# A change to a kernel

A Trainium2 kernel in raw Bass. Each change is traced through the code before it is run; then its result is given, and at the end why.

## The inputs

From the reference program:

~~~python
kernel_name = 'mk_gnn_resnorm_d4_gnn_r32_0b03c5'
~~~

The reference program's inputs, by name, type and shape:

~~~text
x: float32 [3125, 16]
src: int32 [100000]
dst: int32 [100000]
edge_attr_16: float32 [100000, 16]
edge_attr_2: float32 [100000, 2]
edge_attr_3: float32 [100000, 3]
edge_attr_48: float32 [100000, 48]
L1_gnn_fc0_w1: float32 [48, 48]
L1_gnn_fc0_b1: float32 [48]
L1_gnn_fc0_w2: float32 [48, 320]
L1_gnn_fc0_b2: float32 [320]
L1_gnn_fc1_w1: float32 [48, 48]
L1_gnn_fc1_b1: float32 [48]
L1_gnn_fc1_w2: float32 [48, 320]
L1_gnn_fc1_b2: float32 [320]
L1_gnn_bn0_gs: float32 [16]
L1_gnn_bn0_bs: float32 [16]
L1_gnn_bn0_gv: float32 [4]
L1_gnn_bn1_gs: float32 [16]
L1_gnn_bn1_bs: float32 [16]
L2_gnn_W_enet: float32 [2, 256]
L2_gnn_b_enet: float32 [256]
L2_gnn_W_root: float32 [16, 16]
L2_gnn_bias: float32 [16]
L2_gnn_gamma: float32 [16]
L2_gnn_beta: float32 [16]
L3_gnn_W1: float32 [16, 16]
L3_gnn_b1: float32 [16]
L3_gnn_W2: float32 [16, 16]
L3_gnn_b2: float32 [16]
~~~

## The kernel

This version passes the check below. Parts that the changes do not touch are left out, as marked.

~~~python
from contextlib import ExitStack
import concourse.bass as bass
from concourse import mybir
ALU = mybir.AluOpType
ACT = mybir.ActivationFunctionType
AX = mybir.AxisListType
F32 = mybir.dt.float32
BF16 = mybir.dt.bfloat16
F16 = mybir.dt.float16
I32 = mybir.dt.int32
F32R = mybir.dt.float32r
RMAX = bass.bass_isa.ReduceOp.max
P = 128
N = 3125
E = 100000
D = 16
NB = -(-N // P)
NP_ = NB * P
T = 8
SUP = T * P
NSUP = 98
EP = NSUP * SUP
PAIRS = NSUP // 2
EK = 48
NV = 4
MJ = D + NV
MF = D + 3 * NV
EPS = 1e-5
DUMP = NP_ - 1
NC = 5
NH = NB // NC
CW = NC * P
MP = [2 * (MF + 1), 2 * D]
QUADS = PAIRS // 2
GW = NH * 3 * D
AW = NH * D
ABANK = 512 // AW
BIAS = NB - 1
assert PAIRS % 2 == 1 and NSUP % 2 == 0 and EP >= E and NP_ > N
def repeat(ap, axis, n):
    wide = ap.unsqueeze(axis)
    shape = list(wide.shape)
    shape[axis] = n
    return wide.broadcast_to(shape)
def build(nc, a):
    with ExitStack() as ctx:
        def sb(name, shape, dt=F32):
            return ctx.enter_context(nc.sbuf_tensor(name, shape, dt))
        def sem(name):
            return ctx.enter_context(nc.semaphore(name))
        with nc.sbuf_tensor("big", [P, 2, T, NH * MP[0]], F32R) as big, nc.sbuf_tensor("oh5", [P, 2, T, CW], F32R) as oh5:
            pass
        oht = sb("oht", [P, 2, NC, SUP], BF16)
        mk = sb("mk", [P, 2, T, GW], BF16)
        sb("rest", [P, 2 * T * (NH * MP[0] + CW) - NC * SUP - T * GW])
        dst_i = sb("dst_i", [P, NSUP, T], I32)
        dst_f = sb("dst_f", [P, NSUP, T])
        src_i = sb("src_i", [P, NSUP, T], I32)
        src_f = sb("src_f", [P, NSUP, T])
        src_h = sb("src_h", [P, NSUP, T])
        src_v = sb("src_v", [P, NSUP, T])
        src_n = sb("src_n", [P, NSUP, T])
        rhat = sb("rhat", [P, NSUP, T, 3])
        rn = sb("rn", [P, NSUP, T])
# ... lines 65 to 68 left out
        rsq = xtf[:, 0:NSUP * T * 3]
        iota_f = sb("iota_f", [P, NP_])
        pid_i = sb("pid_i", [P, 1], I32)
        pid_f = sb("pid_f", [P, 1])
        ident = sb("ident", [P, P])
        ones = sb("ones", [P, P])
        zeros = sb("zeros", [P, 512], BF16)
        mask = sb("mask", [P, NB])
# ... lines 77 to 91 left out
        oh_h = sb("oh_h", [P, 2, T, NH])
        eat = sb("eat", [P, 2, SUP])
        ht = sb("ht", [P, 2, SUP])
        idx = sb("idx", [P, 2, T], I32)
        gb = sb("gb", [P, 2, T, 32])
        vb = eat[:, :, 0:SUP // 2].bitcast(F16)
        pid_c = sb("pid_c", [P, NC])
        vprod = sb("vprod", [P, T, NV, 3])
# ... lines 100 to 104 left out
        tabb = sb("tabb", [P, NB, 3, D], BF16)
        w1 = [sb(f"w1_{l}", [P, P]) for l in range(2)]
        b1 = [sb(f"b1_{l}", [EK, 1]) for l in range(2)]
        w2 = [sb(f"w2_{l}", [P, MJ * D]) for l in range(2)]
        par = sb("par", [P, 9, D])
# ... lines 110 to 118 left out
        row_v = accf[:, SUP:SUP + SUP // 2].bitcast(F16)
        row_f = ht[0:NSUP, 0, :]
        row_h = ht[0:NSUP, 1, :]
        t1 = sb("t1", [P, NB, 32])
        t2 = sb("t2", [P, NB, 32])
# ... lines 124 to 138 left out
        ps = ctx.enter_context(nc.psum_tensor("ps", [P, 8, 512], F32))
        psf = ps[:, :, :].rearrange("p b n -> p (b n)")
        TBANK = [0, 1, 2, 3, 4, 6, 7]
# ... lines 142 to 153 left out
        s_str = sem("s_str")
        s_sts = sem("s_sts")
# ... lines 156 to 184 left out
        mk_used = {p: sem(f"mk_used{p}") for p in (3, 4)}
        eat_in = [[sem(f"eat_in{l}_{b}") for b in range(2)] for l in range(2)]
        h_mm = [sem(f"h_mm{l}") for l in range(2)]
        h_act = [sem(f"h_act{l}") for l in range(2)]
        w_mm = [sem(f"w_mm{l}") for l in range(2)]
        p_done = [sem(f"p_done{l}") for l in range(2)]
        r_done = [sem(f"r_done{l}") for l in range(2)]
        q_done = [sem(f"q_done{l}") for l in range(2)]
        m_hi = [sem(f"m_hi{l}") for l in range(2)]
        m_lo = [sem(f"m_lo{l}") for l in range(2)]
        l_done = [sem(f"l_done{l}") for l in range(2)]
        a_abs = [sem(f"a_abs{l}") for l in range(2)]
        a_done = [sem(f"a_done{l}") for l in range(2)]
        o_done = [sem(f"o_done{l}") for l in range(2)]
        sc_mm = [sem(f"sc_mm{l}") for l in range(2)]
        vp_done = sem("vp_done")
        vh_done = sem("vh_done")
        vl_done = sem("vl_done")
        tabs = [nc.dram_tensor(f"table{p}", (NP_, w), F32, kind="Internal").ap()
                for p, w in enumerate([D, MF, D, 3 * D // 2, 3 * D // 2])]
        tabw = [D, MF, D, 3 * D // 2, 3 * D // 2]
        vtab = nc.dram_tensor("vtab", (NSUP, SUP), F16, kind="Internal").ap()
# ... lines 207 to 216 left out
        WIN = {0: 0, 2: 1, 3: 2, 4: 3}
        def load_window(eng, s):
            word = eng.value_load(win[0:1, bass.ds(s, 1)], min_val=0, max_val=(1 << 23) - 1)
            lo = eng.snap(word & 31, min_val=0, max_val=NB - 1)
            hi = eng.snap((word >> 5) & 31, min_val=1, max_val=NB)
            off = eng.snap(word >> 10, min_val=0, max_val=4096)
            return lo, hi, off
        @block.sync
        def _(sp):
# ... lines 226 to 232 left out
            for l in range(2):
                sp.dma_start(w1[l][0:EK, :], a[f"w1_{l}"]).then_inc(s_par, 16)
                sp.dma_start(b1[l][:, :], a[f"b1_{l}"].rearrange("(k o) -> k o", o=1)).then_inc(s_par, 16)
                sp.dma_start(w2[l][0:EK + 1, :], a[f"w2_{l}"]).then_inc(s_par, 16)
            sp.dma_start(wst[0:2 * D, :], a["w_enet"]).then_inc(s_par, 16)
            sp.dma_start(wst[2 * D:3 * D, :], a["b_enet"]).then_inc(s_par, 16)
            sp.dma_start(wst[3 * D:4 * D, :], a["w_root"]).then_inc(s_par, 16)
            sp.dma_start(gw1[:, :], a["gw1"]).then_inc(s_par, 16)
            sp.dma_start(gw2[:, :], a["gw2"]).then_inc(s_par, 16)
            for i, n in enumerate(["gs0", "bs0", "gv0", "gs1", "bs1", "bias", "gamma", "beta", "gb1"]):
                k = a[n].shape[0]
                sp.dma_start(par[:, i, 0:k], a[n].rearrange("(o k) -> o k", o=1).broadcast_to([P, k])).then_inc(s_par, 16)
            sp.dma_start(c2[:, :], a["gb2"].rearrange("(o k) -> o k", o=1).broadcast_to([P, D])).then_inc(s_par, 16)
            sp.wait_ge(s_rowv, 1)
            sp.dma_start(vtab, row_v).then_inc(s_vtab, 16)
            with sp.Fori(0, PAIRS) as i:
                for b in range(2):
                    sp.wait_ge(ea_lo, i * 2 + b + 1)
                    sp.dma_start(ea16[:, b, :, :].rearrange("p t f -> p (t f)"),
                                 e16[bass.ds(i * 2 + b, 1), :, :].rearrange("o p f -> p (o f)")).then_inc(ea_in[b], 16)
            def store_table(p):
                sp.wait_ge(s_tabr, p + 1)
                rows = tab[:, :, 0:tabw[p]] if p < 3 else tabbf
                sp.dma_start(tabs[p].rearrange("(q p) f -> p q f", p=P), rows).then_inc(s_tab, 16)
            def load_idx(p, b, s):
                sp.dma_start(idx[:, b, :], gidxv[p][bass.ds(s, 1), :, :].rearrange("o p t -> p (o t)")).then_inc(idx_in[p][b], 16)
            def load_eat(l, b, s):
                sp.wait_ge(h_mm[l], s * 2 + 1)
                sp.dma_start(eat[0:EK, b, :], a["eat"][bass.ds(s, 1), :, :].rearrange("o k n -> k (o n)")).then_inc(eat_in[l][b], 16)
            for p in range(3):
                store_table(p)
                for b in range(2):
                    if p < 2:
                        load_eat(p, b, b)
                    load_idx(p, b, b)
                with sp.Fori(1, PAIRS) as i:
                    for b in range(2):
                        if p < 2:
                            load_eat(p, b, i * 2 + b)
                        sp.wait_ge(g_in[p][b], i * 16 * T)
                        load_idx(p, b, i * 2 + b)
            def load_vb(p, k, s):
                sp.dma_start(vb[:, k, :], vtab[bass.ds(s, 1), :].broadcast_to([P, SUP])).then_inc(vb_in[p][k], 16)
            def refill(p, i, k):
                sp.wait_ge(g_in[p][k], i * 16 * T)
                load_idx(p, k, i * 4 + 2 * k)
                sp.wait_ge(oht_done[p], (i * 2 + k - 1) * NC)
                load_vb(p, k, i * 4 + 2 * k + 1)
            for p in (3, 4):
                store_table(p)
                for k in range(2):
                    load_vb(p, k, 2 * k + 1)
                    load_idx(p, k, 2 * k)
                with sp.Fori(1, QUADS) as i:
                    for k in range(2):
                        refill(p, i, k)
                refill(p, QUADS, 0)
            sp.wait_ge(s_fin, 1)
            full = N // P
            sp.dma_start(a["out"][0:full * P, :].rearrange("(q p) f -> p q f", p=P), x[:, 0:full, :]).then_inc(s_out, 16)
            sp.dma_start(a["out"][full * P:N, :], x[0:N - full * P, full, :]).then_inc(s_out, 16)
            sp.wait_ge(s_out, 32)
            sp.wait_ge(s_tab, 16 * 5)
        @block.gpsimd
        def _(pool):
            nc.gpsimd.iota(iota_i[:, :], [[1, NP_]], base=0, channel_multiplier=0).then_inc(s_iota, 1)
# ... lines 299 to 308 left out
            def gather(p, b, seen):
                pool.sem_inc(s_zero, 1)
                pool.wait_ge(idx_in[p][b], seen * 16)
                pool.sem_inc(s_zero, 1)
                for t in range(T):
                    nc.gpsimd.indirect_dma_start(
                        out=gb[:, b, t, 0:tabw[p]], out_offset=None, in_=tabs[p],
                        in_offset=bass.IndirectOffsetOnAxis(ap=idx[:, b, t:t + 1], axis=0)).then_inc(g_in[p][b], 16)
            for p in range(3):
                pool.wait_ge(s_tab, 16 * (p + 1))
                with pool.Fori(0, PAIRS) as i:
                    for b in range(2):
                        s = i * 2 + b
                        if p < 2:
                            pool.wait_ge(p_done[p], s * T + 1)
                        else:
                            pool.wait_ge(vp_done, s * 3 + 1)
                        gather(p, b, i + 1)
            for p in (3, 4):
                def gather_pair(i, k):
                    pool.wait_ge(g_used[p], i * 2 + k + 1)
                    gather(p, k, i + 1)
# ... lines 331 to 333 left out
                        gather_pair(i, k)
                gather_pair(QUADS, 0)
        @block.scalar
        def _(act):
            taken = [0]
            def root(out, in_):
                act.wait_ge(s_sqi, taken[0] + 1)
                nc.scalar.activation(out, in_, ACT.Sqrt).then_inc(s_sqo, 1)
                taken[0] += 1
            def node_root():
                root(r1_root[:, :], r1[:, :])
            def stat_root():
                root(sv_root[:, :], sv[:, 0:D])
            root(rn_root, rn[:, :, :].rearrange("p s t -> p (s t)"))
            with act.Fori(0, PAIRS) as i:
                for b in range(2):
                    act.wait_ge(ea_in[b], (i + 1) * 16)
                    act.wait_ge(row_used[0], i * 2 + b + 1)
                    nc.scalar.activation(vals[:, b, :, 0:D], ea16[:, b, :, :], ACT.Copy).then_inc(ea_cp, 1)
            act.wait_ge(s_par, 16 * 21)
            node_root()
            node_root()
            for l in range(2):
                act.sem_inc(a_done[l], 2)
                with act.Fori(0, PAIRS) as i:
                    for b in range(2):
                        s = i * 2 + b
                        def hidden(c):
                            act.wait_ge(h_mm[l], s * 2 + c + 4)
                            if c == 0:
                                act.wait_ge(w_mm[l], s * T + 1)
                            nc.scalar.activation(ht[0:EK, b, c * 512:(c + 1) * 512], ps[0:EK, 5, :], ACT.Relu,
                                                 bias=b1[l][:, 0:1]).then_inc(h_act[l], 1)
                        def source_onehots(g):
                            act.wait_ge(sc_mm[l], s * T + 7 + 4 * g)
                            for t in range(g * 4, g * 4 + 4):
                                nc.scalar.activation(oh5[:, b, t, :], iota_f[:, 0:CW], ACT.Abs,
                                                     bias=src_n[:, bass.ds(s, 1), t]).then_inc(a_abs[l], 1)
                            act.wait_ge(a_abs[l], s * T + g * 4 + 4)
                            nc.scalar.activation(oh5[:, b, g * 4:g * 4 + 4, :], oh5[:, b, g * 4:g * 4 + 4, :].bitcast(F32),
                                                 ACT.Relu, bias=ones[:, 0:1], scale=-1.0).then_inc(a_done[l], 1)
                        hidden(0)
                        source_onehots(0)
                        hidden(1)
                        source_onehots(1)
                stat_root()
                if l == 0:
                    stat_root()
                else:
                    node_root()
            with act.Fori(0, PAIRS) as i:
                for b in range(2):
                    s = i * 2 + b
                    act.wait_ge(vp_done, s * 3 + 7)
                    act.wait_ge(row_used[1], s + 1)
                    nc.scalar.activation(v96[:, b, :, 0, :], v48[:, b, :, :], ACT.Copy).then_inc(vh_done, 1)
            stat_root()
            node_root()
            for k in range(2):
                act.wait_ge(s_thi, k + 1)
                nc.scalar.activation(hh[:, :, :], t1[:, :, 0:D], ACT.Tanh).then_inc(s_th, 1)
            node_root()
        @block.tensor
        def _(pe):
            def zero_bank(bk):
                return nc.tensor.matmul(ps[:, bk, :], zeros[:, 0:P], zeros[:, :], start=True, stop=False, skip_group_check=True)
            def window_matmuls(w, s, rhs_of, out_of):
                lo, hi, off = load_window(pe, s)
                with pe.Fori(lo, hi) as c:
                    c = nc.s_assert_within(c, 0, NB - 1, skip_runtime_bounds_check_because="a block index out of the window table")
                    for h in range(2):
                        pe.wait_ge(oh_ready[w][h], off + c + 1)
                        for u in range(T // 2):
                            mm = nc.tensor.matmul(out_of(c), (oh_r if w < 2 else oh_b)[:, h, u, :], rhs_of(h * (T // 2) + u),
                                                  start=False, stop=False, skip_group_check=True)
                        mm.then_inc(oh_used[w][h], 1)
            def partition_sum(k):
                pe.wait_ge(s_str, k + 1)
                nc.tensor.matmul(ps[:, 5, 0:32], ones[:, :], stat[:, :], start=True, stop=True,
                                 skip_group_check=True).then_inc(s_sts, 1)
            def node_product(k, rows, wts):
                K = wts.shape[0]
                pe.wait_ge(s_nmi, k + 1)
                for q in range(NB):
                    tr = nc.tensor.transpose(ps[0:K, TBANK[q // 4], (q % 4) * P:(q % 4 + 1) * P], rows(q), ident[:, :])
                tr.then_inc(s_nmt, 1)
                pe.wait_ge(s_nmc, (k + 1) * 7)
                for q in range(NB):
                    mm = nc.tensor.matmul(ps[:, 5, 64 + q * D:64 + (q + 1) * D], xt[0:K, q, :], wts,
                                          start=True, stop=True, skip_group_check=True)
                mm.then_inc(s_nmo, 1)
            pe.wait_ge(s_setup, 1)
# ... lines 426 to 433 left out
            with pe.Fori(0, PAIRS) as i:
                for b in range(2):
                    s = i * 2 + b
                    pe.wait_ge(ea_cp, s + 1)
                    pe.wait_ge(ea_lo, s + 3)
                    window_matmuls(0, s, lambda t: vals[:, b, t, :], lambda c: psf[:, bass.ds(c * 64, 2 * (D + 1))])
                    nc.tensor.matmul(ps[:, 6, 0:32], zeros[:, 0:P], zeros[:, 0:32], start=True, stop=True)\
                        .then_inc(row_used[0], 1)
            nc.tensor.matmul(ps[:, 6, 0:32], zeros[:, 0:P], zeros[:, 0:32], start=True, stop=True).then_inc(s_accd, 1)
            for l in range(2):
                W = NH * MP[l]
                pe.wait_ge(s_node, l + 1)
                pe.sem_inc(h_mm[l], 3)
                pe.sem_inc(w_mm[l], 9)
                pe.sem_inc(sc_mm[l], 9)
                for bk in range(5):
                    zero_bank(bk)
                def scatter_tile(s, b, t):
                    if t < 2:
                        b, t = b, t + T - 2
                        pe.wait_ge(o_done[l], s * 4 + 1)
                    else:
                        b, t = 1 - b, t - 2
                        if t % 2 == 0:
                            pe.wait_ge(o_done[l], s * 4 + t // 2 + 2)
                        if t % 4 == 0:
                            pe.wait_ge(a_done[l], s * 2 + t // 4 + 1)
                    for c in range(NC):
                        out = ps[:, c, 0:W] if l == 0 else ps[:, c // 3, (c % 3) * W:(c % 3 + 1) * W]
                        mm = nc.tensor.matmul(out, oh5[:, b, t, c * P:(c + 1) * P], big[:, b, t, 0:W],
                                              start=False, stop=False, skip_group_check=True)
                    mm.then_inc(sc_mm[l], 1)
                with pe.Fori(0, PAIRS) as i:
                    for b in range(2):
                        s = i * 2 + b
                        def hidden(c):
                            pe.wait_ge(h_act[l], s * 2 + c + 1)
                            nc.tensor.matmul(ps[:, 5, :], w1[l][:, :], eat[:, b, c * 512:(c + 1) * 512],
                                             start=True, stop=True).then_inc(h_mm[l], 1)
                        pe.wait_ge(eat_in[l][b], (i + 1) * 16)
                        hidden(0)
                        for t in range(T):
                            if t == 2:
                                hidden(1)
                            if t % 4 == 0:
                                pe.wait_ge(h_act[l], s * 2 + t // 4 + 2)
                            pe.wait_ge(p_done[l], s * T + t + 8)
                            nc.tensor.matmul(ps[:, 6 + t % 2, 0:MJ * D], ht[:, b, t * P:(t + 1) * P],
                                             w2[l][:, :], start=True, stop=True).then_inc(w_mm[l], 1)
                            scatter_tile(s, b, t)
                for t in range(T):
                    scatter_tile(NSUP, 0, t)
                for t in range(2):
                    scatter_tile(NSUP + 1, 1, t)
                nc.tensor.matmul(ps[:, 7, 0:32], zeros[:, 0:P], zeros[:, 0:32], start=True, stop=True).then_inc(s_accd, 1)
                if l == 0:
                    for k in range(3):
                        partition_sum(k)
                else:
                    for k in range(3, 5):
                        partition_sum(k)
            pe.wait_ge(s_node, 3)
            for bk in range(7):
                zero_bank(bk)
            with pe.Fori(0, PAIRS) as i:
                for b in range(2):
                    s = i * 2 + b
                    pe.wait_ge(vl_done, s + 3)
                    window_matmuls(1, s, lambda t: v96[:, b, t, :, :].rearrange("p k f -> p (k f)"),
                                   lambda c: psf[:, bass.ds(c * 128, 6 * D)])
                    nc.tensor.matmul(ps[:, 7, 0:32], zeros[:, 0:P], zeros[:, 0:32], start=True, stop=True)\
                        .then_inc(row_used[1], 1)
            nc.tensor.matmul(ps[:, 7, 0:32], zeros[:, 0:P], zeros[:, 0:32], start=True, stop=True).then_inc(s_accd, 1)
            node_product(0, lambda q: acc[:, q, :], wst[:, :])
            for k in range(5, 7):
                partition_sum(k)
            node_product(1, lambda q: x[:, q, :], gw1[:, :])
            for p in (3, 4):
                w = p - 1
# ... lines 513 to 517 left out
                def sums_of(c):
                    at = pe.snap(c * AW + ((c * 43) >> 8) * (512 - ABANK * AW), min_val=0, max_val=5 * 512 - AW)
                    return at
                def gather_tiles(j, k, g):
# ... lines 522 to 526 left out
                    for u in range(2):
                        e = (2 * g + u) * P
                        for c in range(NC):
                            mm = nc.tensor.matmul(ps[:, 5 + g % 3, u * GW:(u + 1) * GW], oht[:, k, c, e:e + P],
                                                  tabc[:, c, :, :], start=(c == 0), stop=(c == NC - 1),
                                                  skip_group_check=True)
                    mm.then_inc(gm_done[p], 1)
                def idle_matmul():
                    return nc.tensor.matmul(ps[:, 4, 480:512], zeros[:, 0:P], zeros[:, 0:32], start=False, stop=False,
                                            skip_group_check=True)
                def step(j, i, k, ahead):
                    s = i * 4 + 2 * k
                    pe.wait_ge(g_in[p][k], (i + 1) * 16 * T)
                    conv_windows(w, s, lambda t: [gb[:, k, t, 0:3 * D // 2].bitcast(BF16)], 3 * D)
                    idle_matmul().then_inc(g_used[p], 1)
                    gather_tiles(j, k, 3)
                    pe.wait_ge(mk_done[p], j * 4 + 9)
                    conv_windows(w, s + 1, lambda t: [mk[:, k, t, n * AW:(n + 1) * AW] for n in range(3)], AW)
                    idle_matmul().then_inc(mk_used[p], 1)
                    if ahead:
                        for g in range(3):
                            gather_tiles(j + 1, 1 - k, g)
                def conv_windows(w, s, parts_of, width):
                    lo, hi, off = load_window(pe, s)
                    with pe.Fori(lo, hi) as c:
                        c = nc.s_assert_within(c, 0, NB - 1, skip_runtime_bounds_check_because="a block index out of the window table")
                        at = sums_of(c)
                        for h in range(2):
                            pe.wait_ge(oh_ready[w][h], off + c + 1)
                            for u in range(T // 2):
                                for part in parts_of(h * (T // 2) + u):
                                    mm = nc.tensor.matmul(psf[:, bass.ds(at, width)], oh_b[:, h, u, :], part,
                                                          start=False, stop=False, skip_group_check=True)
                            mm.then_inc(oh_used[w][h], 1)
                for g in range(3):
                    gather_tiles(0, 0, g)
                with pe.Fori(0, QUADS) as i:
                    for k in range(2):
                        step(i * 2 + k, i, k, True)
                step(PAIRS - 1, QUADS, 0, False)
                idle_matmul().then_inc(s_accd, 1)
# ... lines 568 to 570 left out
        def _(dve):
            V = nc.vector
            chain = [0]
            def link(ins):
                chain[0] += 1
                ins.then_inc(s_dve, 1)
                dve.wait_ge(s_dve, chain[0])
            def bc(ap, n):
                return repeat(ap, len(ap.shape), n)
            roots = [2]
            def square_root(v, root, tmp, k):
                dve.wait_ge(s_sqo, k)
                link(V.tensor_scalar(tmp, root, 1e-30, None, ALU.max))
                link(V.reciprocal(tmp, tmp))
                link(V.tensor_tensor(tmp, tmp, v, ALU.mult))
                link(V.tensor_tensor(root, root, tmp, ALU.add))
                link(V.tensor_scalar(root, root, 0.5, None, ALU.mult))
# ... lines 588 to 658 left out
            def window_onehots(w, s):
                lo, hi, off = load_window(dve, s)
                with dve.Fori(lo, hi) as c:
                    c = nc.s_assert_within(c, 0, NB - 1, skip_runtime_bounds_check_because="a block index out of the window table")
                    for h in range(2):
                        dve.wait_ge(oh_used[w][h], off + c + 1)
                        d = dst_f[:, bass.ds(s, 1), h * 4:h * 4 + 4].rearrange("p o t -> p (o t)")
                        cols = repeat(iota_f[:, bass.ds(c * P, P)], 1, T // 2)
                        V.tensor_tensor((oh_r if w < 2 else oh_b)[:, h, :, :], bc(d, P), cols, ALU.is_equal).then_inc(oh_ready[w][h], 1)
            def one_sup(ap3, s):
                return ap3[:, bass.ds(s, 1), :].rearrange("p o t -> p (o t)")
            with dve.Fori(0, PAIRS) as i:
                for b in range(2):
                    s = i * 2 + b
                    window_onehots(0, s)
            def layer_norm(xx):
                link(V.tensor_reduce(r1[:, :], xx, AX.X, ALU.add))
                link(V.tensor_scalar(r1[:, :], r1[:, :], 1.0 / D, None, ALU.mult))
                link(V.tensor_tensor(xx, xx, bc(r1[:, :], D), ALU.subtract))
                link(V.tensor_tensor(t2[:, :, 0:D], xx, xx, ALU.mult))
                link(V.tensor_reduce(r1[:, :], t2[:, :, 0:D], AX.X, ALU.add))
                roots[0] += 1
                V.tensor_scalar(r1[:, :], r1[:, :], 1.0 / D, EPS, ALU.mult, ALU.add).then_inc(s_sqi, 1)
                square_root(r1[:, :], r1_root[:, :], r1_t[:, :], roots[0])
                link(V.reciprocal(r1[:, :], r1_root[:, :]))
                link(V.tensor_tensor(xx, xx, bc(r1[:, :], D), ALU.mult))
            def clear_scatter():
                link(V.memset(big[:, 0, T - 2:T, :].bitcast(F32), 0.0))
                link(V.memset(oh5[:, 0, T - 2:T, :].bitcast(F32), 0.0))
                link(V.memset(oh5[:, 1, :, :].bitcast(F32), 0.0))
                link(V.memset(oh_h[:, 1, :, :], 0.0))
                link(V.memset(msg[:, 1, :, :], 0.0))
            stats = [0]
            def node_sum(src, n):
                V.tensor_reduce(stat[:, 0:n], src.rearrange("p q f -> p f q"), AX.X, ALU.add).then_inc(s_str, 1)
                stats[0] += 1
                dve.wait_ge(s_sts, stats[0])
            def over_nodes(ap, f):
                return repeat(ap, 1, NB)
            def batch_norm(xx, g, b_):
                node_sum(xx, D)
                link(V.tensor_scalar(sm[:, 0:D], ps[:, 5, 0:D], 1.0 / N, None, ALU.mult))
                link(V.tensor_tensor(xx, xx, over_nodes(sm[:, 0:D], D), ALU.subtract))
                link(V.tensor_tensor(xx, xx, bc(mask[:, :], D), ALU.mult))
                link(V.tensor_tensor(t2[:, :, 0:D], xx, xx, ALU.mult))
                node_sum(t2[:, :, 0:D], D)
                roots[0] += 1
                V.tensor_scalar(sv[:, 0:D], ps[:, 5, 0:D], 1.0 / N, EPS, ALU.mult, ALU.add).then_inc(s_sqi, 1)
                square_root(sv[:, 0:D], sv_root[:, :], sv_t[:, :], roots[0])
                link(V.reciprocal(sv[:, 0:D], sv_root[:, :]))
# ... lines 709 to 714 left out
            a0 = psf[:, 0:NB * 64].rearrange("p (q f) -> p q f", f=64)
            V.tensor_scalar(r1[:, :], a0[:, :, D], 1.0, None, ALU.add).then_inc(s_sqi, 1)
            square_root(r1[:, :], r1_root[:, :], r1_t[:, :], 2)
            link(V.reciprocal(dinv[:, :], r1_root[:, :]))
            link(V.tensor_scalar(rcd[:, :], a0[:, :, D], 1.0, None, ALU.max))
            link(V.reciprocal(rcd[:, :], rcd[:, :]))
            link(V.tensor_copy(t1[:, :, 0:D], a0[:, :, 0:D]))
            link(V.tensor_tensor(t1[:, :, 0:D], t1[:, :, 0:D], a0[:, :, D + 1:2 * D + 1], ALU.add))
            link(V.tensor_tensor(t1[:, :, 0:D], t1[:, :, 0:D], bc(rcd[:, :], D), ALU.mult))
            link(V.tensor_tensor(x[:, :, :], x[:, :, :], t1[:, :, 0:D], ALU.add))
            layer_norm(x[:, :, :])
            V.tensor_copy(tab[:, :, 0:D], x[:, :, :]).then_inc(s_tabr, 1)
            clear_scatter()
            dve.sem_inc(s_node, 1)
            for l in range(2):
                p = l
                dve.sem_inc(h_act[l], 1)
                dve.sem_inc(p_done[l], 9)
                dve.sem_inc(r_done[l], 2)
                dve.sem_inc(o_done[l], 1)
                dve.sem_inc(m_lo[l], 1)
                dve.sem_inc(l_done[l], 1)
                if l == 0:
                    dve.sem_inc(q_done[l], 1)
                W = MF if l == 0 else D
                L = W + 1 if l == 0 else W
                I_, J_ = (D, MJ) if l == 0 else (MJ, D)
                m0 = NV if l == 0 else 0
                def split_messages(s, b):
                    dve.wait_ge(r_done[l], s * 4 + 2)
                    if l == 0:
                        dve.wait_ge(q_done[l], s + 1)
                    dve.wait_ge(o_done[l], s * 4 + 1)
                    V.tensor_copy(parts[l][:, b, :, 0:W], msg[:, b, :, m0:m0 + W]).then_inc(m_hi[l], 1)
                def low_messages(s, b):
                    dve.wait_ge(m_hi[l], s + 1)
                    V.tensor_tensor(parts[l][:, b, :, L:L + W], msg[:, b, :, m0:m0 + W],
                                    parts[l][:, b, :, 0:W].bitcast(F32), ALU.subtract).then_inc(m_lo[l], 1)
                def spread_messages(s, b, g):
                    if g == 0:
                        dve.wait_ge(l_done[l], s + 1)
                        dve.wait_ge(m_lo[l], s + 2)
                        dve.wait_ge(sc_mm[l], s * T + 1)
                    if g == 3:
                        dve.wait_ge(sc_mm[l], s * T + 3)
                    V.tensor_tensor(big[:, b, 2 * g:2 * g + 2, 0:NH * MP[l]].rearrange("p t (h f) -> p t h f", h=NH),
                                    repeat(parts[l][:, b, 2 * g:2 * g + 2, :].bitcast(F32), 2, NH),
                                    bc(oh_h[:, b, 2 * g:2 * g + 2, :], MP[l]), ALU.mult).then_inc(o_done[l], 1)
                with dve.Fori(0, PAIRS) as i:
                    for b in range(2):
                        s = i * 2 + b
                        rh = rhat[:, bass.ds(s, 1), :, :].rearrange("p o t c -> p (o t) c")
                        dve.wait_ge(g_in[p][b], (i + 1) * 16 * T)
                        if l == 1:
                            V.tensor_tensor(vprod[:, :, :, :], gb[:, b, :, 0:12].rearrange("p t (j c) -> p t j c", c=3),
                                            repeat(rh, 2, NV), ALU.mult).then_inc(q_done[l], 1)
                            dve.wait_ge(q_done[l], s * 2 + 1)
                            V.tensor_reduce(gb[:, b, :, 28:32], vprod[:, :, :, :], AX.X, ALU.add).then_inc(q_done[l], 1)
                            dve.wait_ge(q_done[l], s * 2 + 2)
                        def reduce_pair(g):
                            pv = prod[:, (2 * g) % 4:(2 * g) % 4 + 2, :].rearrange("p t (i j) -> p t i j", j=J_)
                            dve.wait_ge(p_done[l], s * T + 2 * g + 11)
                            if g == 0:
                                dve.wait_ge(m_lo[l], s + 1)
                            V.tensor_reduce(msg[:, b, 2 * g:2 * g + 2, 0:J_], pv.rearrange("p t i j -> p t j i"),
                                            AX.X, ALU.add).then_inc(r_done[l], 1)
                        for t in range(T):
                            dve.wait_ge(w_mm[l], s * T + t + 10)
                            if t % 2 == 0:
                                dve.wait_ge(r_done[l], s * 4 + t // 2 + 1)
                            xin = gb[:, b, t, 0:D] if l == 0 else gb[:, b, t, 12:32]
                            wv = ps[:, 6 + t % 2, 0:MJ * D].rearrange("p (i j) -> p i j", j=J_)
                            pv = prod[:, t % 4, :].rearrange("p (i j) -> p i j", j=J_)
                            V.tensor_tensor(pv, wv, bc(xin, J_), ALU.mult).then_inc(p_done[l], 1)
                            if t % 2 == 0 and t > 0:
                                reduce_pair(t // 2 - 1)
                            if t == 0:
                                split_messages(s, 1 - b)
                            if t == 1:
                                low_messages(s, 1 - b)
                            if t % 2 == 1:
                                spread_messages(s, 1 - b, t // 2)
                        dve.wait_ge(o_done[l], s * 4 + 5)
                        V.tensor_tensor(oh_h[:, b, :, :], bc(one_sup(src_h, s), NH), repeat(iota_f[:, 0:NH], 1, T),
                                        ALU.is_equal).then_inc(l_done[l], 1)
                        reduce_pair(3)
                        if l == 0:
                            dve.wait_ge(r_done[l], s * 4 + 6)
                            V.tensor_tensor(msg[:, b, :, MJ:MJ + 12].rearrange("p t (j c) -> p t j c", c=3),
                                            bc(msg[:, b, :, 0:NV], 3), repeat(rh, 2, NV),
                                            ALU.mult).then_inc(q_done[l], 1)
                split_messages(NSUP, 1)
                low_messages(NSUP, 1)
                for g in range(4):
                    spread_messages(NSUP, 1, g)
                dve.wait_ge(s_accd, l + 2)
                if l == 0:
                    t1c = t1[:, :, :].rearrange("p (h c) f -> p h c f", c=NC)
                    rcc = rcs[:, :].rearrange("p (h c) -> p h c", c=NC)
                    for c in range(NC):
                        av = ps[:, c, 0:NH * MP[0]].rearrange("p (h f) -> p h f", h=NH)
                        link(V.tensor_scalar(rcc[:, :, c], av[:, :, MF], 1.0, None, ALU.max))
                        link(V.tensor_copy(t1c[:, :, c, 0:MF], av[:, :, 0:MF]))
                        link(V.tensor_tensor(t1c[:, :, c, 0:MF], t1c[:, :, c, 0:MF], av[:, :, MF + 1:2 * MF + 1], ALU.add))
                    link(V.reciprocal(rcs[:, :], rcs[:, :]))
                    link(V.tensor_tensor(rcs[:, :], rcs[:, :], mask[:, :], ALU.mult))
                    link(V.tensor_tensor(t1[:, :, 0:MF], t1[:, :, 0:MF], bc(rcs[:, :], MF), ALU.mult))
                    link(V.tensor_scalar(tab[:, :, 12:MF], t1[:, :, 0:D], 0.25, None, ALU.mult))
                    link(V.tensor_scalar(tab[:, :, 0:12], t1[:, :, D:MF], 0.25 * 3.0 ** 0.5, None, ALU.mult))
                    batch_norm(tab[:, :, 12:MF], GS0, BS0)
                    link(V.tensor_tensor(t2[:, :, 0:12], tab[:, :, 0:12], tab[:, :, 0:12], ALU.mult))
                    node_sum(t2[:, :, 0:12], 12)
                    link(V.tensor_copy(sm[:, 0:12], ps[:, 5, 0:12]))
                    link(V.tensor_reduce(sv[:, 0:NV], sm[:, 0:12].rearrange("p (j c) -> p j c", c=3), AX.X, ALU.add))
                    roots[0] += 1
# ... lines 830 to 836 left out
                    dve.sem_inc(s_node, 1)
                else:
                    t1c = t1[:, :, :].rearrange("p (h c) f -> p h c f", c=NC)
                    for c in range(NC):
                        W5 = NH * MP[1]
                        av = ps[:, c // 3, (c % 3) * W5:(c % 3 + 1) * W5].rearrange("p (h f) -> p h f", h=NH)
                        link(V.tensor_copy(t1c[:, :, c, 0:D], av[:, :, 0:D]))
                        link(V.tensor_tensor(t1c[:, :, c, 0:D], t1c[:, :, c, 0:D], av[:, :, D:2 * D], ALU.add))
                    link(V.tensor_tensor(t1[:, :, 0:D], t1[:, :, 0:D], bc(rcs[:, :], D), ALU.mult))
                    link(V.tensor_scalar(t1[:, :, 0:D], t1[:, :, 0:D], float(MJ) ** -0.5, None, ALU.mult))
                    batch_norm(t1[:, :, 0:D], GS1, BS1)
                    link(V.tensor_tensor(x[:, :, :], x[:, :, :], t1[:, :, 0:D], ALU.add))
                    layer_norm(x[:, :, :])
                    dve.wait_ge(s_tab, 32)
# ... lines 851 to 853 left out
            def node_product(K):
                k = products[0]
                products[0] += 1
                dve.wait_ge(s_nmt, k + 1)
                for j in range(7):
                    n = min(4, NB - 4 * j)
                    V.tensor_copy(xt[0:K, 4 * j:4 * j + n, :],
                                  ps[0:K, TBANK[j], 0:n * P].rearrange("k (n c) -> k n c", c=P)).then_inc(s_nmc, 1)
                dve.wait_ge(s_nmo, k + 1)
                return ps[:, 5, 64:64 + NB * D].rearrange("p (q f) -> p q f", f=D)
            def scaled_table(res):
                link(V.tensor_tensor(tab[:, :, 0:D], res, bc(dinv[:, :], D), ALU.mult))
                link(V.tensor_copy(tabb[:, :, 0, :], tab[:, :, 0:D]))
                link(V.tensor_tensor(t2[:, :, 0:D], tab[:, :, 0:D], tabb[:, :, 0, :], ALU.subtract))
                link(V.tensor_copy(tabb[:, :, 1, :], t2[:, :, 0:D]))
                link(V.tensor_tensor(t2[:, :, 0:D], t2[:, :, 0:D], tabb[:, :, 1, :], ALU.subtract))
                chain[0] += 1
                V.tensor_copy(tabb[:, :, 2, :], t2[:, :, 0:D]).then_inc(s_dve, 1)
                dve.wait_ge(s_dve, chain[0])
                dve.sem_inc(s_tabr, 1)
            def edge_network():
                dve.sem_inc(vp_done, 4)
                dve.sem_inc(vl_done, 2)
                with dve.Fori(0, PAIRS) as i:
                    for b in range(2):
# ... lines 879 to 881 left out
                        for k in range(2):
                            ek = ea2[:, bass.ds(s, 1), :, k].rearrange("p o t -> p (o t)")
                            V.tensor_tensor(v48[:, b, :, k * D:(k + 1) * D], gb[:, b, :, 0:D], bc(ek, D),
                                            ALU.mult).then_inc(vp_done, 1)
# ... lines 886 to 891 left out
            def convolution(p):
                w = p - 1
                dve.sem_inc(g_used[p], 2)
                dve.sem_inc(mk_done[p], 5)
                def source_onehots(j, i, k):
                    s = i * 4 + 2 * k + 1
                    dve.wait_ge(mk_done[p], j * 4 + 1)
                    V.tensor_tensor(oh_h[:, k, :, :], bc(one_sup(src_h, s), NH), repeat(iota_f[:, 0:NH], 1, T),
                                    ALU.is_equal).then_inc(hh_done[p], 1)
                    dve.wait_ge(gm_done[p], j * 4 + 1)
                    dve.wait_ge(vb_in[p][k], (i + 1) * 16)
                    for c in range(NC):
                        V.tensor_scalar(oht[:, k, c, :], vb[:, k, :], pid_c[:, c:c + 1], None,
                                        ALU.is_equal).then_inc(oht_done[p], 1)
                def step(j, i, k, ahead):
                    s = i * 4 + 2 * k
# ... lines 908 to 923 left out
            for p in range(2, 5):
# ... lines 925 to 950 left out
                else:
# ... lines 952 to 958 left out
                    V.tensor_tensor(t1[:, :, 0:D], t2[:, :, 0:D],
                                    over_nodes(par[:, C1, :] if p == 3 else c2[:, :], D), ALU.add).then_inc(s_thi, 1)
                    dve.wait_ge(s_th, p - 2)
                    if p == 3:
# ... lines 963 to 971 left out
def kernel(**inputs):
# ... lines 973 to 977 left out
    def pad_rows(v, n, fill=0):
        out = np.full((n,) + v.shape[1:], fill, v.dtype)
        out[:v.shape[0]] = v
        return out
# ... lines 982 to 998 left out
        w1 = np.zeros((EK, P), np.float32)
# ... lines 1000 to 1013 left out
    for name, v in arrays.items():
        v = np.ascontiguousarray(v)
        feeds[f"in_{name}"] = v
        aps[name] = nc.dram_tensor(f"in_{name}", v.shape, mb.dt.from_np(v.dtype), kind="ExternalInput").ap()
    aps["out"] = nc.dram_tensor("out_x", (N, D), mb.dt.float32, kind="ExternalOutput").ap()
# ... lines 1019 to 1022 left out
~~~

## The check

Each version is built for the chip and then run in the instruction-level simulator with its race detector on. The run must end, and the outputs must be finite and agree with the reference within bounds. A version can fail by a data race, a semaphore race, a deadlock, NaN or inf, wrong values, a read of memory that it has not written, or a refusal by the build. The simulator fills memory that was never written with NaN and refuses most reads of bytes that still belong to an earlier tile.

## Change 1, to the kernel above

~~~diff
--- before.py
+++ after.py
@@ -30,6 +30,7 @@
 NC = 5
 NH = NB // NC
 CW = NC * P
+AT = 7
 MP = [2 * (MF + 1), 2 * D]
 QUADS = PAIRS // 2
 GW = NH * 3 * D
@@ -256,8 +257,8 @@
                 sp.dma_start(tabs[p].rearrange("(q p) f -> p q f", p=P), rows).then_inc(s_tab, 16)
             def load_idx(p, b, s):
                 sp.dma_start(idx[:, b, :], gidxv[p][bass.ds(s, 1), :, :].rearrange("o p t -> p (o t)")).then_inc(idx_in[p][b], 16)
-            def load_eat(l, b, s):
-                sp.wait_ge(h_mm[l], s * 2 + 1)
+            def load_eat(l, b, s, n=None):
+                sp.wait_ge(h_mm[l], (s if n is None else n) * 2 + 1)
                 sp.dma_start(eat[0:EK, b, :], a["eat"][bass.ds(s, 1), :, :].rearrange("o k n -> k (o n)")).then_inc(eat_in[l][b], 16)
             for p in range(3):
                 store_table(p)
@@ -271,6 +272,8 @@
                             load_eat(p, b, i * 2 + b)
                         sp.wait_ge(g_in[p][b], i * 16 * T)
                         load_idx(p, b, i * 2 + b)
+                if p < 2:
+                    load_eat(p, 0, NSUP - 1, NSUP)
             def load_vb(p, k, s):
                 sp.dma_start(vb[:, k, :], vtab[bass.ds(s, 1), :].broadcast_to([P, SUP])).then_inc(vb_in[p][k], 16)
             def refill(p, i, k):
@@ -355,27 +358,29 @@
             node_root()
             for l in range(2):
                 act.sem_inc(a_done[l], 2)
+                def hidden(s, b, c):
+                    act.wait_ge(h_mm[l], s * 2 + c + 4)
+                    if c == 0:
+                        act.wait_ge(w_mm[l], s * T + 1)
+                    nc.scalar.activation(ht[0:EK, b, c * 512:(c + 1) * 512], ps[0:EK, 5, :], ACT.Relu,
+                                         bias=b1[l][:, 0:1]).then_inc(h_act[l], 1)
+                def source_onehots(s, b, t0, t1):
+                    act.wait_ge(sc_mm[l], s * T + t1 + 3)
+                    for t in range(t0, t1):
+                        nc.scalar.activation(oh5[:, b, t, :], iota_f[:, 0:CW], ACT.Abs,
+                                             bias=src_n[:, bass.ds(s, 1), t]).then_inc(a_abs[l], 1)
+                    act.wait_ge(a_abs[l], s * AT + t1)
+                    nc.scalar.activation(oh5[:, b, t0:t1, :], oh5[:, b, t0:t1, :].bitcast(F32),
+                                         ACT.Relu, bias=ones[:, 0:1], scale=-1.0).then_inc(a_done[l], 1)
+                hidden(0, 0, 0)
+                hidden(0, 0, 1)
                 with act.Fori(0, PAIRS) as i:
                     for b in range(2):
                         s = i * 2 + b
-                        def hidden(c):
-                            act.wait_ge(h_mm[l], s * 2 + c + 4)
-                            if c == 0:
-                                act.wait_ge(w_mm[l], s * T + 1)
-                            nc.scalar.activation(ht[0:EK, b, c * 512:(c + 1) * 512], ps[0:EK, 5, :], ACT.Relu,
-                                                 bias=b1[l][:, 0:1]).then_inc(h_act[l], 1)
-                        def source_onehots(g):
-                            act.wait_ge(sc_mm[l], s * T + 7 + 4 * g)
-                            for t in range(g * 4, g * 4 + 4):
-                                nc.scalar.activation(oh5[:, b, t, :], iota_f[:, 0:CW], ACT.Abs,
-                                                     bias=src_n[:, bass.ds(s, 1), t]).then_inc(a_abs[l], 1)
-                            act.wait_ge(a_abs[l], s * T + g * 4 + 4)
-                            nc.scalar.activation(oh5[:, b, g * 4:g * 4 + 4, :], oh5[:, b, g * 4:g * 4 + 4, :].bitcast(F32),
-                                                 ACT.Relu, bias=ones[:, 0:1], scale=-1.0).then_inc(a_done[l], 1)
-                        hidden(0)
-                        source_onehots(0)
-                        hidden(1)
-                        source_onehots(1)
+                        source_onehots(s, b, 0, 4)
+                        hidden(s + 1, 1 - b, 0)
+                        source_onehots(s, b, 4, AT)
+                        hidden(s + 1, 1 - b, 1)
                 stat_root()
                 if l == 0:
                     stat_root()
@@ -463,28 +468,31 @@
                         mm = nc.tensor.matmul(out, oh5[:, b, t, c * P:(c + 1) * P], big[:, b, t, 0:W],
                                               start=False, stop=False, skip_group_check=True)
                     mm.then_inc(sc_mm[l], 1)
+                def hidden(s, b, n, c):
+                    if c == 0:
+                        pe.wait_ge(eat_in[l][b], n * 16)
+                    pe.wait_ge(h_act[l], s * 2 + c + 1)
+                    nc.tensor.matmul(ps[:, 5, :], w1[l][:, :], eat[:, b, c * 512:(c + 1) * 512],
+                                     start=True, stop=True).then_inc(h_mm[l], 1)
+                hidden(0, 0, 1, 0)
+                hidden(0, 0, 1, 1)
                 with pe.Fori(0, PAIRS) as i:
                     for b in range(2):
                         s = i * 2 + b
-                        def hidden(c):
-                            pe.wait_ge(h_act[l], s * 2 + c + 1)
-                            nc.tensor.matmul(ps[:, 5, :], w1[l][:, :], eat[:, b, c * 512:(c + 1) * 512],
-                                             start=True, stop=True).then_inc(h_mm[l], 1)
-                        pe.wait_ge(eat_in[l][b], (i + 1) * 16)
-                        hidden(0)
                         for t in range(T):
-                            if t == 2:
-                                hidden(1)
                             if t % 4 == 0:
                                 pe.wait_ge(h_act[l], s * 2 + t // 4 + 2)
                             pe.wait_ge(p_done[l], s * T + t + 8)
                             nc.tensor.matmul(ps[:, 6 + t % 2, 0:MJ * D], ht[:, b, t * P:(t + 1) * P],
                                              w2[l][:, :], start=True, stop=True).then_inc(w_mm[l], 1)
                             scatter_tile(s, b, t)
+                            if t in (3, 5):
+                                hidden(s + 1, 1 - b, i + 1 + b, t // 2 - 1)
                 for t in range(T):
                     scatter_tile(NSUP, 0, t)
                 for t in range(2):
                     scatter_tile(NSUP + 1, 1, t)
+                pe.wait_ge(h_act[l], (NSUP + 1) * 2 + 1)
                 nc.tensor.matmul(ps[:, 7, 0:32], zeros[:, 0:P], zeros[:, 0:32], start=True, stop=True).then_inc(s_accd, 1)
                 if l == 0:
                     for k in range(3):
@@ -752,7 +760,7 @@
                                     parts[l][:, b, :, 0:W].bitcast(F32), ALU.subtract).then_inc(m_lo[l], 1)
                 def spread_messages(s, b, g):
                     if g == 0:
-                        dve.wait_ge(l_done[l], s + 1)
+                        dve.wait_ge(l_done[l], s * 2 + 1)
                         dve.wait_ge(m_lo[l], s + 2)
                         dve.wait_ge(sc_mm[l], s * T + 1)
                     if g == 3:
@@ -792,6 +800,10 @@
                                 split_messages(s, 1 - b)
                             if t == 1:
                                 low_messages(s, 1 - b)
+                            if t == 4:
+                                dve.wait_ge(sc_mm[l], s * T + 11)
+                                V.tensor_scalar(oh5[:, b, AT, :], iota_f[:, 0:CW], src_v[:, bass.ds(s, 1), AT], None,
+                                                ALU.is_equal).then_inc(l_done[l], 1)
                             if t % 2 == 1:
                                 spread_messages(s, 1 - b, t // 2)
                         dve.wait_ge(o_done[l], s * 4 + 5)
~~~

### Trace

**1. The diff, hunk by hunk.**
- `AT = 7` is a new constant.
- SP: `load_eat` gets `n` for its wait. After each layer's loop, one extra load puts row NSUP-1 into `eat[:,0]`.
- ACT: `hidden` moves one super ahead, with two calls before the loop. `source_onehots` covers tiles 0:4 and 4:7, with new thresholds on `sc_mm` and `a_abs`.
- PE: `hidden` moves one super ahead to t=3 and t=5, with two calls before the loop. A `h_act` wait is added before `s_accd`. Bank 5, `eat`, `h_mm` and `eat_in` are touched.
- DVE: `l_done` now counts 2 per super. At t==4 a new `tensor_scalar` writes `oh5[:, b, 7, :]` after an `sc_mm` wait.

**2. Eat loads.** Does every load wait for the last reader of its buffer? `h_mm` starts at 3 and gains 2 per super. Super s overwrites super s-2's buffer, whose reads finish at 3+2(s-1)=2s+1, and the wait is `n*2+1`. For s=2 this is 5, for s=50 it is 101. For the extra load n=98 gives 197, reached when supers 0..96 are read. The source row is 97, in range. It is the 50th load on buffer 0.

PE waits `n*16` with n=`i+1+b`. At b=0 it reads super 2i+1, the (i+1)-th load of buffer 1. At b=1 it reads super 2i+2, the (i+2)-th load of buffer 0. At i=48, b=1, n=50 needs 800 and 50 loads give 800. The loads on one `eat_in` semaphore are not in flight together, since each waits for reads that waited on the previous one. The DMA rule that only the full 16 means landed is respected.

**3. Can SP starve the earlier hidden?** For even s+1=2i, SP first passes `g_in[p][1] >= (i-1)*128`, the gather of super 2i-3=s-2. Pool issues that gather after `p_done >= (s-2)*8+1`, products through super s-4. For odd s+1=2i+1, the preceding wait is for the gather of super 2i-2=s-2, which is equally old. The eat load of s+1 needs hidden s-1, issued in PE iteration s-2. Nothing here points forward.

**4. PSUM bank 5 and `ht`.** PE hidden waits `h_act >= 2s+c+1`. `h_act` starts at 1, so every earlier activation has finished reading bank 5. ACT waits `h_mm >= 2s+c+4`, exactly its own matmul (first: 4=3+1).

ACT's overwrite of `ht` for super s+1 waits `w_mm >= 8(s+1)+1`. With 9 at the start, that is every product through super s-1, the last user of that half. For s+1=98 the value is 785, and the final total is 793. PE product t=0 waits 2s+2 and t=4 waits 2s+3, the two halves of super s. The two prologue halves bring `h_act` to 3, which satisfies both at s=0.

**5. Cycle between PE and ACT?** ACT in iteration s:
- One-hots 0:4 wait `sc_mm >= 8s+7`, PE iteration s-1 at t=5.
- Hidden c=0 needs PE t=3 of iteration s.
- One-hots 4:7 need `sc_mm >= 8s+10`, t=0 of iteration s.
- Hidden c=1 needs PE t=5.

PE in iteration s needs at t=2 `a_done >= 2s+1`, the first group of super s-1. At t=3 it needs `h_act >= 2s+3`, ACT's last call of iteration s-1. At t=5 it needs hidden(s+1,0), whose matmul was at t=3. At t=6 it needs `a_done >= 2s+2`, again iteration s-1. Each dependency is on older work, so the cycle does not form.

**6. ACT's one-hot overwrite.** Tiles 0..3 of slot b were last read in iteration s-1 at t=2..5, so `sc_mm`=9+8(s-1)+6=8s+7, and t1=4 gives 8s+7. Tiles 4..6 were last read at t=6 and t=7 of s-1 and t=0 of s, so 8s+10, and t1=7 gives 8s+10. Tile 7 is excluded, so the lower threshold is enough. `a_abs` gains 7 per super: waits of 7s+4 and 7s+7 match. `a_done` still gains 2 per super.

**7. New DVE tile: write after read.** The old tile 7 of slot b is read in iteration s at t=1, giving 9+8s+2=8s+11, the wait written. For s=0, slot 0 tile 7 is the cleared one; its read ends at 11. Could this wait hang? DVE has already passed `w_mm >= 8s+14` at t=4, and in PE order that product follows scatter t=1. So it cannot. ACT writes only 0:7, which is disjoint.

**8. New DVE tile: read after write.** Super s's tile 7 is scattered in PE iteration s+2 at t=1, with only `o_done >= 4(s+2)+1` waited at t=0. Does that cover the new write? The threshold requires all spreads through DVE iteration s+1. Spread g=0 of that iteration waits `l_done >= 2(s+1)+1`; from 1 at the start this needs both increments of every super through s. So the write is complete before that spread, and the chain reaches PE.

At s=0 the spread needs 1; at s=1 it needs 3. The last call, with NSUP, needs 197=1+2*98. `scatter_tile(NSUP + 1, 1, 1)` waits 397=1+4*99, after that last spread. Super 96's tile 7 at `scatter_tile(NSUP, 0, 1)` needs 393, and iteration 97's spread waited 195, covering super 96.

**9. Is the new operand legal and equal in value?** `oh5` is F32R in SBUF, written whole by a tensor_scalar with a [P,1] F32 scalar; 640 columns fit. The ACT form gives relu(1-|iota+`src_n`|), a one-hot if `src_n` is minus the value below 640. The lines writing `src_v` and `src_n` are left out. The printed `row_v`, `vtab` and `pid_c` comparison over five 128-wide chunks uses the v values over the same 0..639 range, and `src_h` supplies the factor of 640. `src_v` is a separate persistent buffer. Nothing printed contradicts equality; both forms give exact 0 or 1.

**10. Layer end.** The extra hidden(98) leaves bank 5 being read by ACT while `partition_sum` will write it. The added wait is (98+1)*2+1=199, and `h_act` ends at 1+2*99=199. `s_accd` follows, then DVE's statistics, so bank 5 is free. The next layer's first `load_eat(1,0,0)` sits behind `s_tabr` and PE's `h_mm` seed after `s_node`, both after `s_accd`. The later `vb` alias of `eat` is written only from p=3 on.

ACT's parameter `t1` shadows the tile only inside `source_onehots`; the Tanh line uses the outer one. `hidden` indexes no table with s, so s=98 goes out of bounds nowhere. The removed PE `eat_in` wait reappears inside hidden c=0.

**11. Weighing.** No fault is found. The riskiest access is PE's read of the DVE-made tile 7, closed by `dve.wait_ge(l_done[l], s * 2 + 1)` before the spread that PE awaits through `o_done`. The remaining doubt is the unprinted `src_v` definition. The forecast is a pass.

Verdict before the run: it passes the check (chance of passing: 90 in 100).

### Result

The version passed the check.

## Why change 1 passed

A near version failed with a data race:

~~~text
PsumBankConflict: PSUM bank conflict (core 0): PE WRITE(ps) and the earlier Activation READ(ps) both use PSUM bank 5, partitions 0-31, and nothing orders them: the earlier instruction is Activation instruction #1181 and engine PE is only synchronized with Activation instructions through #1180.
Prior Instruction I-1051 : ACT Activation wait:S[h_mm0]>=R[Activation_tmp_1048] out=[dt.float32@ht_set+512:[[2048, 48], [1, 512]]] in=[dt.float32@ps_set+2560:[[4096, 48], [1, 512]], dt.float32@b1_0_set:[[1, 48], [1, 1]], 1, 0] func=ActivationFunctionType.Relu  update:S[h_act0]++1
[cut]
~~~

From that version to this one:

~~~diff
--- before.py
+++ after.py
@@ -493,4 +493,5 @@
                 for t in range(2):
                     scatter_tile(NSUP + 1, 1, t)
+                pe.wait_ge(h_act[l], (NSUP + 1) * 2 + 1)
                 nc.tensor.matmul(ps[:, 7, 0:32], zeros[:, 0:P], zeros[:, 0:32], start=True, stop=True).then_inc(s_accd, 1)
                 if l == 0:
~~~

The easiest place to break is the end of each layer. ACT's last loop trip now runs `hidden(s + 1, 1 - b, 1)` for s+1=98, a super that no product consumes. PE's last own wait on this semaphore, in hidden(98) with c=1, is 98*2+2=198. `h_act` ends at 1+2*99=199, so the last ACT read of bank 5 stays unobserved. `partition_sum` then writes `ps[:, 5, 0:32]` after waiting only on `s_str`.

The added `pe.wait_ge(h_act[l], (NSUP + 1) * 2 + 1)` asks for 199 and closes this. Without it, the message names ACT #1181 unobserved, with PE synchronized through #1180. The prior instruction, I-1051, is a Relu from bank 5 into `ht_set+512`: slot 0, c=1, layer 0, which fits hidden(98). The PE writer's text is cut; it is likely the first `partition_sum`.

In the kernel before the change the product at s=97, t=4 waited 97*2+3=197=1+2*98, the final count there.

The rule comes from the message, and the Trainium skill's PSUM page agrees: two engines must be ordered per bank × 32-partition quadrant, whatever the columns. A real collision would raise `PSUM_COLLISION`; not run on the chip.

The new `oh5` tile 7 is held by `l_done` at `s * 2 + 1` through `o_done`.

The trace in hindsight. The forecast was right. Step 10 decided it: it saw bank 5 "being read by ACT while `partition_sum` will write it" and closed it with 199=1+2*99, exactly the line the near version lacks. The other counts recompute: 197, 800, 785, 793, 8s+7, 8s+10, 8s+11, 397, 393, 195.

Step 8 is loose in "only `o_done >= 4(s+2)+1` waited at t=0": the `t < 2` branch makes that wait at t=1 too, with the same value, so its closure stands. Step 9 rested on left-out definitions of `src_v`, `src_n` and `src_h`; the pass shows in the simulator that the outputs computed with the new tile agree within the check's bounds. Step 11 ranked tile 7 as riskiest; the near version's run shows bank 5 as a proven break point.

To carry over. When a producer–consumer stage is moved one trip ahead, the extra final trip has no consumer, so check that its last PSUM read by another engine is waited for before the bank's next writer, counting the semaphore to its final value.
